# Four-deep ring for the centring stage of phase 1, an earlier start of centring, and batch-norm statistics aggregated in two parts

A Trainium2 kernel in raw Bass, reviewed for correctness before it was run.

## The reference

~~~python
import numpy as np
import jax
import jax.numpy as jnp
def _softmax(x, axis=-1):
    return jax.nn.softmax(x, axis=axis)
def _gelu(x):
    return jax.nn.gelu(x, approximate=True)
def _silu(x):
    return jax.nn.silu(x)
def _sigmoid(x):
    return jax.nn.sigmoid(x)
def _layernorm(x, axis=-1, eps=1e-05):
    m = jnp.mean(x, axis=axis, keepdims=True)
    v = jnp.var(x, axis=axis, keepdims=True)
    return (x - m) / jnp.sqrt(v + eps)
def _scatter_add(tgt, idx, src, axis=0):
    return tgt.at[idx].add(src)
def _segment_sum(src, seg, n):
    return jax.ops.segment_sum(src, seg, n)
kernel_name = 'mk_metaformer_d1_conv_nchw256_r2_1e14a9'
def setup_inputs(seed: int=0):
    np.random.seed(seed)
    _w = jnp.asarray
    def _rec_inputs():
        import jax
        import jax.numpy as jnp
        _gk = jax.random.key(seed)
        x = -0.0002091 + 1 * jax.random.normal(jax.random.fold_in(_gk, 1), (32, 128, 56, 56), jnp.float32)
        return x
    x = _rec_inputs()
    def _L0_conv_setup():
        import jax, jax.numpy as jnp
        import numpy as np
        EPS = 1e-05
        @jax.custom_vjp
        def sign_a(x):
            return jnp.sign(x)
        def _sign_a_fwd(x):
            return (jnp.sign(x), x)
        def _sign_a_bwd(x, g):
            return (g * (jnp.abs(x) <= 1.0).astype(g.dtype),)
        sign_a.defvjp(_sign_a_fwd, _sign_a_bwd)
        @jax.custom_vjp
        def sign_w(x):
            return jnp.sign(x)
        def _sign_w_fwd(x):
            return (jnp.sign(x), None)
        def _sign_w_bwd(_, g):
            return (g,)
        sign_w.defvjp(_sign_w_fwd, _sign_w_bwd)
        def quant_weight_W2(w):
            wc = jnp.clip(w - jnp.mean(w, axis=1, keepdims=True), -1.0, 1.0)
            alpha = jnp.mean(jnp.abs(wc), axis=(1, 2, 3), keepdims=True)
            return sign_w(wc) * alpha
        key = jax.random.key(seed)
        kx, kw, kb, kg, kbt = jax.random.split(key, 5)
        x = jax.random.normal(kx, (32, 128, 56, 56), jnp.float32)
        w = jax.random.normal(kw, (128, 128, 3, 3), jnp.float32) * 0.05
        b = jax.random.normal(kb, (128,), jnp.float32) * 0.01
        gamma = 1.0 + 0.1 * jax.random.normal(kg, (128,), jnp.float32)
        beta = 0.1 * jax.random.normal(kbt, (128,), jnp.float32)
        return {'x': x, 'w': w, 'b': b, 'gamma': gamma, 'beta': beta}
    _L0_conv_all = _L0_conv_setup()
    _L0_conv_in = {k: v for k, v in _L0_conv_all.items() if k in ('w', 'b', 'gamma', 'beta')}
    del _L0_conv_all
    def _L0_ffn_setup():
        import jax, jax.numpy as jnp
        import numpy as np
        B, S, D = (8, 2048, 128)
        H = 4 * D
        CAPACITY = 0.5
        key = jax.random.key(seed)
        ks = jax.random.split(key, 6)
        x = jax.random.normal(ks[0], (B, S, D), dtype=jnp.float32)
        attention_mask = jnp.zeros((B, 1, 1, S), dtype=jnp.float32)
        wr = jax.random.normal(ks[1], (D, 1), dtype=jnp.float32) * 0.02
        br = jnp.zeros((1,), dtype=jnp.float32)
        w1 = jax.random.normal(ks[2], (D, H), dtype=jnp.float32) * 0.02
        b1 = jnp.zeros((H,), dtype=jnp.float32)
        w2 = jax.random.normal(ks[3], (H, D), dtype=jnp.float32) * 0.02
        b2 = jnp.zeros((D,), dtype=jnp.float32)
        return {'x': x, 'attention_mask': attention_mask, 'wr': wr, 'br': br, 'w1': w1, 'b1': b1, 'w2': w2, 'b2': b2}
    _L0_ffn_all = _L0_ffn_setup()
    _L0_ffn_in = {k: v for k, v in _L0_ffn_all.items() if k in ('attention_mask', 'wr', 'br', 'w1', 'b1', 'w2', 'b2')}
    del _L0_ffn_all
    return {'x': x, 'L0_conv_w': _L0_conv_in['w'], 'L0_conv_b': _L0_conv_in['b'], 'L0_conv_gamma': _L0_conv_in['gamma'], 'L0_conv_beta': _L0_conv_in['beta'], 'L0_ffn_attention_mask': _L0_ffn_in['attention_mask'], 'L0_ffn_wr': _L0_ffn_in['wr'], 'L0_ffn_br': _L0_ffn_in['br'], 'L0_ffn_w1': _L0_ffn_in['w1'], 'L0_ffn_b1': _L0_ffn_in['b1'], 'L0_ffn_w2': _L0_ffn_in['w2'], 'L0_ffn_b2': _L0_ffn_in['b2']}
def reference(x, L0_conv_w, L0_conv_b, L0_conv_gamma, L0_conv_beta, L0_ffn_attention_mask, L0_ffn_wr, L0_ffn_br, L0_ffn_w1, L0_ffn_b1, L0_ffn_w2, L0_ffn_b2):
    import jax
    import jax.numpy as jnp
    def _L0_conv_ref(x, w, b, gamma, beta):
        import jax, jax.numpy as jnp
        import numpy as np
        EPS = 1e-05
        @jax.custom_vjp
        def sign_a(x):
            return jnp.sign(x)
        def _sign_a_fwd(x):
            return (jnp.sign(x), x)
        def _sign_a_bwd(x, g):
            return (g * (jnp.abs(x) <= 1.0).astype(g.dtype),)
        sign_a.defvjp(_sign_a_fwd, _sign_a_bwd)
        @jax.custom_vjp
        def sign_w(x):
            return jnp.sign(x)
        def _sign_w_fwd(x):
            return (jnp.sign(x), None)
        def _sign_w_bwd(_, g):
            return (g,)
        sign_w.defvjp(_sign_w_fwd, _sign_w_bwd)
        def quant_weight_W2(w):
            wc = jnp.clip(w - jnp.mean(w, axis=1, keepdims=True), -1.0, 1.0)
            alpha = jnp.mean(jnp.abs(wc), axis=(1, 2, 3), keepdims=True)
            return sign_w(wc) * alpha
        xa = sign_a(x)
        wq = quant_weight_W2(w)
        y = jax.lax.conv_general_dilated(xa, wq, window_strides=(1, 1), padding=[(1, 1), (1, 1)], dimension_numbers=('NCHW', 'OIHW', 'NCHW'))
        y = y + b[None, :, None, None]
        mean = jnp.mean(y, axis=(0, 2, 3), keepdims=True)
        var = jnp.var(y, axis=(0, 2, 3), keepdims=True)
        y = (y - mean) * jax.lax.rsqrt(var + EPS)
        y = y * gamma[None, :, None, None] + beta[None, :, None, None]
        return jax.nn.relu(y)
    def _L0_ffn_ref(x, attention_mask, wr, br, w1, b1, w2, b2):
        import jax, jax.numpy as jnp
        import numpy as np
        B, S, D = (8, 2048, 128)
        H = 4 * D
        CAPACITY = 0.5
        b, s, d = x.shape
        weights = (jnp.einsum('bsd,do->bso', x, wr) + br)[..., 0]
        k = max(1, int(CAPACITY * s))
        kk = k - 1 if k > 1 else 1
        _, idx = jax.lax.top_k(weights, k)
        sel_idx = idx[:, :kk]
        sel = jnp.take_along_axis(x, sel_idx[:, :, None], axis=1)
        h = jax.nn.gelu(jnp.einsum('bkd,dh->bkh', sel, w1) + b1)
        y = jnp.einsum('bkh,hd->bkd', h, w2) + b2
        w_sel = jnp.take_along_axis(weights, sel_idx, axis=1)
        y = y * w_sel[..., None]
        batch_idx = jnp.arange(b)[:, None]
        processed = jnp.zeros_like(x).at[batch_idx, sel_idx].set(y)
        return processed + x
    def _gn(v, G=32, eps=1e-05):
        B_, C_, H_, W_ = v.shape
        g = v.reshape(B_, G, C_ // G, H_, W_)
        m = jnp.mean(g, axis=(2, 3, 4), keepdims=True)
        s = jnp.var(g, axis=(2, 3, 4), keepdims=True)
        return ((g - m) / jnp.sqrt(s + eps)).reshape(v.shape)
    def _ln_c(v, eps=1e-06):
        m = jnp.mean(v, axis=1, keepdims=True)
        s = jnp.var(v, axis=1, keepdims=True)
        return (v - m) / jnp.sqrt(s + eps)
    def _ln_t(v, eps=1e-05):
        m = jnp.mean(v, axis=-1, keepdims=True)
        s = jnp.var(v, axis=-1, keepdims=True)
        return (v - m) / jnp.sqrt(s + eps)
    def _to_tokens(v):
        B_, C_, H_, W_ = v.shape
        return v.reshape(B_, C_, H_ * W_).transpose(0, 2, 1)
    def _from_tokens(t, like):
        B_, C_, H_, W_ = like.shape
        return t.transpose(0, 2, 1).reshape(B_, C_, H_, W_)
    x = x + _L0_conv_ref(_ln_c(x), L0_conv_w, L0_conv_b, L0_conv_gamma, L0_conv_beta)
    t = _to_tokens(x)
    t = t + _L0_ffn_ref(_ln_t(t), L0_ffn_attention_mask, L0_ffn_wr, L0_ffn_br, L0_ffn_w1, L0_ffn_b1, L0_ffn_w2, L0_ffn_b2)
    x = _from_tokens(t, x)
    return x
_drawn_inputs = setup_inputs
def setup_inputs(seed=0):
    import zlib
    import numpy as np
    out = dict(_drawn_inputs(seed))
    spreads = {'L0_ffn_b1': (0.0, 0.8), 'L0_ffn_b2': (0.0, 0.8)}
    factors = {'L0_conv_b': 8.0, 'L0_ffn_wr': 8.0, 'L0_ffn_w1': 8.0, 'L0_ffn_w2': 8.0}
    for name, (base, spread) in spreads.items():
        noise = np.random.default_rng([zlib.crc32(name.encode()), seed]).standard_normal(out[name].shape)
        drawn = base * np.exp(spread * noise) if base else spread * noise
        out[name] = jnp.asarray(drawn.astype(out[name].dtype))
    for name, factor in factors.items():
        out[name] = (out[name] * factor).astype(out[name].dtype)
    return out
~~~

## The kernel before

This version passed the check below.

Parts that the change does not touch are left out, as marked.

~~~python
import numpy as np
import concourse.bass as bass
from concourse import mybir
from contextlib import ExitStack
C = 128
SIDE = 56
TOK = SIDE * SIDE
ROWS = 8
T = ROWS * SIDE
NCH = TOK // T
TAPS = 9
PAD = SIDE + 2
TILE = 112
NT = TOK // TILE
TPG = T // TILE
HID = 512
NB = HID // C
TOP = max(1, int(0.5 * TOK)) - 1
HALF = (NCH + 1) // 2
CAND = 16
COLS = 32
NQ = C // COLS
SUB = C // CAND
SLEN = TOK // SUB
ROUNDS = 8
MR_ROWS, MR_COLS = 98, 32
EPS = 1e-5
PIECES = 3
T_SCALE = 1024.0
W_TOP = 2.0 ** 14
K_ID, K_CEN, K_STRI, K_TRIU, K_ONES, K_CAND, K_CIDX, K_MHALF, K_END = (
    0, 128, 256, 384, 416, 544, 560, 561, 561 + NT)
def constants():
    t = np.zeros((C, K_END), np.float32)
    p, q = np.arange(C)[:, None], np.arange(C)[None, :]
    t[:, K_ID:K_ID + C] = p == q
    t[:, K_CEN:K_CEN + C] = (p == q) - 1.0 / C
# ... lines 38 to 42 left out
    t[:, K_MHALF:K_END] = -0.5
    return t
POS = 2 * NB * NCH
RELU_AT = [9, 10, 21, 29, 34, 42, 50]
TRANSPOSE_AT = [1, 3, 4, 5, 9, 10, 11]
VAR_AT = 11
STAT_AT = 23
NORM_AT = [31, 39, 51, 54, 63, 72, 74]
BASE_AT = [35, 42, 54, 58, 65, 74, 83]
ROUTER_AT = [26]
COUNT_AT = [36, 39, 43, 46, 50, 53, 56, 61]
MASK_AT = 67
SCAN_AT = 68
OUT_AT = [25, 28, 31, 34, 38, 44, 49]
GATE_OUT_AT = 17
ROWS_AT = 24
def block_kernel(nc, consts, x_in, cw_in, cb_in, gamma_in, beta_in, wr_in, br_in, w1_in, b1_in,
# ... lines 60 to 62 left out
    ALU = mybir.AluOpType
    ACT = mybir.ActivationFunctionType
    AX = mybir.AxisListType
    x_v = x_in.rearrange("b c h w -> (b c) (h w)")
    out_v = out.rearrange("b c h w -> (b c) (h w)")
    y_dram = nc.dram_tensor("y_int", [n_img * C, TOK], f16).ap()
    g_dram = nc.dram_tensor("gate_row", [n_img, TOK], f32).ap()
    w_dram = nc.dram_tensor("w_row", [n_img, TOK], f32).ap()
    with ExitStack() as ctx:
        def sb(name, shape, dt):
            return ctx.enter_context(nc.sbuf_tensor(name, shape, dt))
        def sem(name):
            return ctx.enter_context(nc.semaphore(name))
        kt = sb("kt", [C, K_END], f32)
        ident = kt[:, K_ID:K_ID + C]
        centre_r = sb("centre_r", [C, C], f32r)
        ones_b = sb("ones_b", [C, C], bf16)
        cwT = sb("cwT", [C, TAPS, C], bf16)
        w1_h = sb("w1_h", [C, HID], f16)
        w1_l = sb("w1_l", [C, HID], f16)
# ... lines 83 to 88 left out
        wsel_l = sb("wsel_l", [C, 2 * COLS], f16)
        wr_s = sb("wr_s", [C, 1], f32)
        norms = sb("norms", [C, 2], f32)
        roots = sb("roots", [C, 2], f32)
        up = sb("up", [C, 2], f32)
        undo = sb("undo", [C, 2], f32)
        sm = sb("sm", [C, 32], f32)
        (bound, abs_sum, bn_ve, bn_r, mean_y, bias_d) = (sm[:, i:i + 1] for i in range(6))
        half = sm[:, 6:8]
        squares = sm[:, 8:10]
        wmean = sm[:, 16:16 + TAPS]
        bn_mv = sm[:, 26:28]
        ident_b = sb("ident_b", [C, C], bf16)
        steps = sb("steps", [C, ROUNDS], f32)
        candc = sb("candc", [C, ROUNDS], f32)
        neg_b = sb("neg_b", [C, 1], f32)
        cand0 = sb("cand0", [C, 1], f32)
        alpha = sb("alpha", [C, 1], f32)
        bn_s = sb("bn_s", [C, 1], f32)
        bn_t = sb("bn_t", [C, 1], f32)
        xb = [sb(f"xb{b}", [C, TOK], f32) for b in range(2)]
        y16 = [sb(f"y16{b}", [C, TOK], f16) for b in range(2)]
        base = [sb(f"base{b}", [C, TOK], f32) for b in range(2)]
        yo = [sb(f"yo{b}", [C, TOK], f32) for b in range(2)]
        th = sb("th", [C, TOK], f16)
        tl = sb("tl", [C, TOK], f16)
        sg = [yo[b][:, 0:PAD * PAD // 2].bitcast(bf16).rearrange("p (r w) -> p r w", w=PAD) for b in range(2)]
        bnst = base[0][:, 0:n_img * NCH * 6].rearrange("p (g s) -> p g s", s=6)
        xh = [sb(f"xh{b}", [C, T], f32r) for b in range(2)]
        xl = [sb(f"xl{b}", [C, T], f32r) for b in range(2)]
        zr = [sb(f"zr{b}", [C, T], f32) for b in range(2)]
        ur = [sb(f"ur{b}", [C, T], f32) for b in range(2)]
        tr = [sb(f"tr{b}", [C, T], f32) for b in range(2)]
        hs = [sb(f"hs{b}", [C, NB, T], f32) for b in range(2)]
        cw, cwc = (o[:, TOK - C * TAPS:TOK] for o in yo)
        cwa = base[1][:, 0:C * TAPS]
        cws = base[1][:, C * TAPS:C * TAPS * 3 // 2].bitcast(bf16).rearrange("o (t i) -> o t i", i=C)
        w1_f = base[1][:, 2 * C * TAPS:2 * C * TAPS + HID]
        rows = sb("rows", [C, TOK], bf16)
        st = sb("st", [TILE, NT, 6], f32)
        stw = sb("stw", [TILE, 6, NT], f32)
        rm = sb("rm", [TILE, 2, NT], f32)
# ... lines 131 to 134 left out
        junk = sb("junk", [C, SLEN], bf16)
        wk = sb("wk", [MR_ROWS, MR_COLS], f32)
        mk = sb("mk", [MR_ROWS, 8, MR_COLS], f32)
        gate_all = sb("gate_all", [C, TOK], f32)
        et = sb("et", [MR_COLS, MR_ROWS], f32)
        srch = sb("srch", [C, 8], f32)
        lo_c, cand_c, rowg_c, rowe_c, off_c, idx_c = (srch[:, i:i + 1] for i in range(6))
        cnt_c = sb("cnt_c", [C, 1], f16)
        cand_sel = sb("cand_sel", [C, CAND - 1], f16)
        reached = sb("reached", [C, CAND - 1], f32)
        ps = ctx.enter_context(nc.psum_tensor("ps", [C, 8, 512], f32))
        H_BANK, Y_BANK, T_BANK, BC0, BC1 = 0, 4, 5, 6, 7
        CEN_BANK, CONV_BANK = 0, 2
        ties_sb = mk[:, 2, :]
        cnt_ps = ps[:, T_BANK, 0:CAND - 1]
        off_ps = ps[0:MR_ROWS, T_BANK, T:T + 1]
        cw_loaded = sem("cw_loaded")
        kt_loaded = sem("kt_loaded")
        x0_begun = sem("x0_begun")
        params_in = sem("params_in")
        prep = sem("prep")
        prep_pool = sem("prep_pool")
        squares_ready = sem("squares_ready")
        squares_summed = sem("squares_summed")
        bound_ready = sem("bound_ready")
        bound_rooted = sem("bound_rooted")
        cw_centred = sem("cw_centred")
        abs_summed = sem("abs_summed")
        cw_signed = sem("cw_signed")
        cw_transposed = sem("cw_transposed")
        tables_ready = sem("tables_ready")
        var_bn_ready = sem("var_bn_ready")
        bn_rooted = sem("bn_rooted")
        cw_ready = sem("cw_ready")
        border_clear = sem("border_clear")
        x_in_s = [sem(f"x_in{b}") for b in range(2)]
        xh_ready = sem("xh_ready")
        split_ready = sem("split_ready")
        centred = sem("centred")
# ... lines 174 to 221 left out
        def wait_count(eng, semaphore, value):
            if not (isinstance(value, int) and value <= 0):
                eng.wait_ge(semaphore, value)
        def pairs(eng, body, first, last, lo, hi):
            for n in range(lo, first):
                body(n, n % 2)
            turns = (last - first) // 2
            with eng.Fori(0, turns) as k:
                body(k * 2 + first, first % 2)
                body(k * 2 + (first + 1), (first + 1) % 2)
            for n in range(first + 2 * turns, hi):
                body(n, n % 2)
        def is_int(n):
            return isinstance(n, int)
        def has(n, low=0, high=n_img):
            return not is_int(n) or low <= n < high
        def cut(t, c, size=T):
            return t[:, c * size:(c + 1) * size]
        LOW_PART_AT = [p + 1 for p in NORM_AT]
        def due(table, shift, n, b, pos):
            steps = [table] if is_int(table) else table
            found = []
            for at, m, mb in ((pos, n + shift, (b + shift) % 2), (pos + POS, n + shift - 1, (b + shift + 1) % 2)):
                if at in steps and has(m):
                    found.append((m, mb, steps.index(at)))
            return found
        def done(table, shift, n, pos):
            steps = [table] if is_int(table) else table
            if is_int(n):
                return sum((m - shift) * POS + p < n * POS + pos for m in range(n_img) for p in steps)
            return (n + shift) * len(steps) + (sum(p < pos for p in steps) - sum(p - POS >= pos for p in steps))
        MASK_STEPS = 5
        PART = (slice(0, HALF * T), slice(HALF * T, TOK))
        P1 = (1, n_img - 1)
        P2 = (3, n_img - 3)
        block = ctx.enter_context(nc.Block())
        @block.sync
        def _(sp):
            sp.dma_start(cw, cw_in.rearrange("o i h w -> o (i h w)")).then_inc(cw_loaded, 16)
            sp.dma_start(xb[0][:, 0:HALF * T], x_v[0:C, 0:HALF * T]).then_inc(x0_begun, 16)
            sp.dma_start(xb[0][:, HALF * T:TOK], x_v[0:C, HALF * T:TOK]).then_inc(x_in_s[0], 16)
            sp.dma_start(xb[1][:, :], x_v[C:2 * C, :]).then_inc(x_in_s[1], 16)
            sp.dma_start(w1_f, w1_in).then_inc(params_in, 16)
            sp.dma_start(w2_c[:, :, :], w2_in.rearrange("(n p) d -> p n d", p=C)).then_inc(params_in, 16)
# ... lines 266 to 272 left out
            def load_x(n, b, part):
                sp.dma_start(xb[b][:, PART[part]], x_v[bass.ds(n * C, C), PART[part]]).then_inc(xy_in[b][part], 16)
            def load_y(n, b, part):
                sp.dma_start(y16[b][:, PART[part]], y_dram[bass.ds(n * C, C), PART[part]]
                             ).then_inc(xy_in[b][part], 16)
            def phase1(n, b):
                sp.wait_ge(split_ready, (n + 1) * NCH)
                if has(n + 2):
                    sp.dma_start(xb[b][:, :], x_v[bass.ds((n + 2) * C, C), :]).then_inc(x_in_s[b], 16)
                else:
                    for part in range(2):
# ... lines 284 to 287 left out
            for b in range(2):
                sp.wait_ge(y_saved[b], 16 * (n_img // 2))
                sp.wait_ge(bn_taken, (n_img - 1 + b) * NCH)
                for part in range(2):
                    load_y(b, b, part)
# ... lines 293 to 329 left out
            for b in range(2):
                sp.wait_ge(out_saved[b], 32 * (n_img // 2))
        @block.gpsimd
        def _(pool):
# ... lines 334 to 341 left out
            def residual(n, b, c):
                pool.wait_ge(relu_ready, n * NCH + c + 1)
                nc.gpsimd.tensor_tensor(cut(xb[b], c), cut(xb[b], c), zr[(b + c) % 2][:, :],
                                        ALU.add).then_inc(x1_ready, 1)
            def low_part(n, b, c):
                pool.wait_ge(th_ready, n * NCH + c + 1)
                nc.gpsimd.tensor_tensor(cut(tl, c), tr[(b + c) % 2][:, :], cut(th, c),
                                        ALU.subtract).then_inc(tl_ready, 1)
            def add_base(m, b, c):
                g = m * NCH + c
                pool.wait_ge(gated, g + 1)
                pool.wait_ge(base_ready, g + 1)
                nc.gpsimd.tensor_tensor(cut(yo[b], c), cut(yo[b], c), cut(base[b], c),
                                        ALU.add).then_inc(out_ready, 1)
            def phase2(n, b):
                for pos in range(POS):
# ... lines 358 to 363 left out
                    for m, mb, c in due(LOW_PART_AT, 1, n, b, pos):
                        if has(m - 1):
                            pool.wait_ge(h_done, ((m - 1) * NCH + c + 1) * NB)
                            pool.wait_ge(w_done, m)
                        low_part(m, mb, c)
                    for m, mb, c in due([p + 1 for p in OUT_AT], -1, n, b, pos):
                        add_base(m, mb, c)
            pairs(pool, phase2, *P2, -2, n_img + 1)
        @block.scalar
        def _(act):
            act.dma_start(kt[:, :], consts).then_inc(kt_loaded, 16)
            act.wait_ge(cw_centred, 1)
            nc.scalar.activation(cwa, cwc, ACT.Abs, accum_out=abs_sum).then_inc(abs_summed, 1)
            nc.scalar.activation(cws, cwc.rearrange("o (i t) -> o t i", t=TAPS),
                                 ACT.Sign).then_inc(cw_signed, 1)
            for t in range(TAPS):
                act.wait_ge(cw_transposed, t + 1)
                nc.scalar.activation(cwT[:, t, :], ps[:, t % 2, 0:C // 2].bitcast(bf16),
                                     ACT.Copy).then_inc(cw_ready, 1)
            def sign(n, b, c):
                g = n * NCH + c
                act.wait_ge(centred, g + 1)
                if c == 0:
                    if has(n - 2):
                        act.wait_ge(conv_done, (n - 1) * NCH)
                    if is_int(n) and n < 2:
                        act.wait_ge(border_clear, n + 1)
                bank = CEN_BANK + (b + c) % 2
                nc.scalar.activation(sg[b][:, 1 + c * ROWS:1 + (c + 1) * ROWS, 1:1 + SIDE],
                                     ps[:, bank, 0:T].rearrange("p (r w) -> p r w", w=SIDE),
                                     ACT.Sign).then_inc(signed, 1)
            for c in range(NCH):
                sign(0, 0, c)
            def phase1(n, b):
                for c in range(NCH):
                    act.wait_ge(conv_done, n * NCH + c + 1)
                    if c == 0 and has(n - 2):
                        act.wait_ge(y_saved[b], (n - b) * 8)
                        act.wait_ge(bn_taken, (n - 1) * NCH)
                    nc.scalar.activation(cut(y16[b], c), ps[:, CONV_BANK + (b + c) % 2, 0:T],
                                         ACT.Copy).then_inc(y_copied, 1)
                    if has(n + 1):
                        sign(n + 1, 1 - b, c)
            pairs(act, phase1, 3, n_img - 1, 0, n_img)
            act.wait_ge(coef_ready, 2)
            def phase2(n, b):
                for pos in range(POS):
                    slot, j = divmod(pos, 2 * NB)
                    if j < NB and has(n):
                        g = n * NCH + slot
                        act.wait_ge(h_done, g * NB + j + 1)
                        if j == 0:
                            wait_count(act, y_done, g - 1)
                        nc.scalar.activation(hs[(b + slot) % 2][:, j, :], ps[:, H_BANK + j, 0:T],
                                             ACT.Gelu_apprx_tanh, bias=b1c[:, j:j + 1],
                                             scale=undo[:, 1:2]).then_inc(h_ready, 1)
                    if j == 2 * NB - 1 and (has(n) and slot > 0 or slot == 0 and has(n - 1)):
                        c = (slot - 1) % NCH
                        m, mb = (n, b) if slot > 0 else (n - 1, 1 - b)
                        act.wait_ge(y_done, m * NCH + c + 1)
                        if c == 0 and has(m - 2):
                            act.wait_ge(out_saved[mb], (m - mb) * 16)
                        nc.scalar.activation(cut(yo[mb], c), ps[:, Y_BANK, 0:T], ACT.Identity,
                                             bias=b2_c).then_inc(y_taken, 1)
                    for m, mb, _ in due(ROWS_AT, 1, n, b, pos):
# ... lines 429 to 439 left out
                    for m, mb, c in due(RELU_AT, 2, n, b, pos):
                        if c in (0, HALF):
                            act.wait_ge(xy_in[mb][c // HALF], (m - mb) * 16 + 32)
                        wait_count(act, x1_ready, m * NCH + c - 1)
                        nc.scalar.activation(zr[(mb + c) % 2][:, :], cut(y16[mb], c), ACT.Relu,
                                             bias=bn_t[:, :], scale=bn_s[:, :]).then_inc(relu_ready, 1)
                    for m, mb, c in due(LOW_PART_AT, 1, n, b, pos):
# ... lines 447 to 449 left out
                        act.wait_ge(t_ready, m * NCH + c + 1)
                        nc.scalar.activation(cut(th, c), tr[(mb + c) % 2][:, :], ACT.Copy).then_inc(th_ready, 1)
            pairs(act, phase2, *P2, -2, n_img + 1)
        @block.vector
        def _(dve):
            done = [0]
            def link(ins):
                done[0] += 1
                ins.then_inc(prep, 1)
                dve.wait_ge(prep, done[0])
            V = nc.vector
            dve.wait_ge(kt_loaded, 16)
            V.tensor_copy(ident_b[:, :], ident).then_inc(tables_ready, 1)
            V.tensor_copy(centre_r[:, :], kt[:, K_CEN:K_CEN + C]).then_inc(tables_ready, 1)
            def split(n, b, c):
                g = n * NCH + c
                if is_int(n) and n == 0:
                    if c in (0, HALF):
                        dve.wait_ge(x_in_s[0] if c else x0_begun, 16)
                elif c == 0:
                    dve.wait_ge(x_in_s[b], (n - b) * 8 + 16)
                wait_count(dve, centred, g - 1)
                V.tensor_copy(xh[(b + c) % 2][:, :], cut(xb[b], c)).then_inc(xh_ready, 1)
            def split_low(n, b, c):
                dve.wait_ge(xh_ready, n * NCH + c + 1)
                V.tensor_tensor(xl[(b + c) % 2][:, :], cut(xb[b], c), xh[(b + c) % 2][:, :].bitcast(f32),
                                ALU.subtract).then_inc(split_ready, 1)
            dve.wait_ge(cw_loaded, 16)
            link(V.tensor_reduce(wmean, cw.rearrange("o (i t) -> o t i", t=TAPS), AX.X, ALU.add))
            link(V.tensor_scalar(wmean, wmean, 1.0 / C, None, ALU.mult))
            cw3 = cw.rearrange("o (i t) -> o i t", t=TAPS)
            cwc3 = cwc.rearrange("o (i t) -> o i t", t=TAPS)
            for t in range(TAPS):
                last = V.tensor_scalar(cwc3[:, :, t], cw3[:, :, t], wmean[:, t:t + 1], -1.0, ALU.subtract, ALU.max)
            link(last)
            V.tensor_scalar(cwc, cwc, 1.0, None, ALU.min).then_inc(cw_centred, 1)
            for c in range(NCH):
                split(0, 0, c)
                split_low(0, 0, c)
            def batch_stats(n, b, c):
                g = n * NCH + c
                dve.wait_ge(y_copied, g + 1)
                V.bn_stats(bnst[:, bass.ds(g, 1), :], cut(y16[b], c)).then_inc(bn_taken, 1)
            def phase1(n, b):
                for c in range(NCH):
                    if has(n + 1):
# ... lines 496 to 507 left out
            link(V.tensor_tensor(w1_s[:, :], w1_f, w1_f, ALU.mult))
            V.tensor_reduce(squares[:, 1:2], w1_s[:, :], AX.X, ALU.add).then_inc(squares_ready, 1)
            phase1(1, 1)
            dve.wait_ge(squares_summed, 1)
            link(V.tensor_scalar(norms[:, :], ps[:, BC0, 0:2], float(C), 1e-30, ALU.mult, ALU.add))
            V.tensor_scalar(norms[:, 1:2], norms[:, 1:2], 1.0 / C, None, ALU.mult).then_inc(bound_ready, 1)
            phase1(2, 0)
            dve.wait_ge(bound_rooted, 1)
            link(V.tensor_scalar(undo[:, :].bitcast(i32), roots[:, :].bitcast(i32), 0x7F800000, None,
                                 ALU.bitwise_and))
            link(V.tensor_scalar(undo[:, :], undo[:, :], 1.0 / W_TOP, None, ALU.mult))
            link(V.reciprocal(up[:, :], undo[:, :]))
            V.tensor_scalar(undo[:, :], undo[:, :], 1.0 / T_SCALE, None, ALU.mult)
            V.tensor_scalar(w1_s[:, :], w1_f, up[:, 1:2], None, ALU.mult)
            link(V.tensor_scalar(wr_s[:, :], wr_c, up[:, 0:1], None, ALU.mult))
            dve.wait_ge(prep_pool, 2)
            V.tensor_copy(w1_h[:, :], w1_s[:, :])
            link(V.tensor_copy(wsel_h[:, COLS:COLS + 1], wr_s[:, :]))
            V.tensor_tensor(w1_l[:, :], w1_s[:, :], w1_h[:, :], ALU.subtract)
            link(V.tensor_tensor(wsel_l[:, COLS:COLS + 1], wr_s[:, :], wsel_h[:, COLS:COLS + 1], ALU.subtract))
            link(V.scalar_tensor_tensor(lo_c, br_c, -1.0, br_c, ALU.mult, ALU.max))
            link(V.tensor_tensor(bound, roots[:, 0:1], lo_c, ALU.add))
            link(V.tensor_scalar(bound.bitcast(i32), bound.bitcast(i32), 0x7F800000, None, ALU.bitwise_and))
            link(V.tensor_scalar(neg_b[:, :], bound, -2.0, None, ALU.mult))
            for r in range(ROUNDS):
                last = V.tensor_scalar(steps[:, r:r + 1], neg_b[:, :], -2.0 / CAND ** (r + 1), None, ALU.mult)
            link(last)
            link(V.tensor_scalar(candc[:, :], steps[:, :], kt[:, K_CIDX:K_CIDX + 1], None, ALU.mult))
            link(V.tensor_tensor(cand0[:, :], neg_b[:, :], candc[:, 0:1], ALU.add))
            pairs(dve, phase1, 3, n_img - 1, 3, n_img)
            batch_stats(n_img - 1, (n_img - 1) % 2, NCH - 1)
            dve.wait_ge(bn_taken, n_img * NCH)
            link(V.bn_aggr(bn_mv, bnst[:, :, :]))
            dve.wait_ge(abs_summed, 1)
            link(V.tensor_scalar(alpha[:, :], abs_sum, 1.0 / (C * TAPS), None, ALU.mult))
            link(V.scalar_tensor_tensor(mean_y, bn_mv[:, 0:1], alpha[:, :], cb_c, ALU.mult, ALU.add))
            link(V.tensor_scalar(bn_ve, bn_mv[:, 1:2], alpha[:, :], alpha[:, :], ALU.mult, ALU.mult))
            V.tensor_scalar(bn_ve, bn_ve, EPS, None, ALU.add).then_inc(var_bn_ready, 1)
            link(V.tensor_tensor(bias_d, cb_c, mean_y, ALU.subtract))
            dve.wait_ge(bn_rooted, 1)
            link(V.tensor_tensor(bn_r, bn_r, gamma_c, ALU.mult))
            V.tensor_tensor(bn_s[:, :], bn_r, alpha[:, :], ALU.mult).then_inc(coef_ready, 1)
            V.scalar_tensor_tensor(bn_t[:, :], bias_d, bn_r, beta_c, ALU.mult, ALU.add).then_inc(coef_ready, 1)
            def tile_stats(m, c):
                dve.wait_ge(transposed, m * NCH + c + 1)
                for i in range(TPG):
                    last = V.bn_stats(st[:, c * TPG + i, :], ps[0:TILE, BC0 + c % 2, i * C:(i + 1) * C])
                last.then_inc(stats_taken, 1)
            STAT_STEPS = 6
# ... lines 557 to 560 left out
            def token_variance(m):
                dve.wait_ge(stats_taken, (m + 1) * NCH)
                V.tensor_tensor(mean2, st[:, :, 1], st[:, :, 4], ALU.add)
                link_stat(V.tensor_tensor(dif, st[:, :, 1], st[:, :, 4], ALU.subtract), m, 1)
                V.tensor_tensor(m2sum, st[:, :, 2], st[:, :, 5], ALU.add)
                link_stat(V.tensor_tensor(sq, dif, dif, ALU.mult), m, 2)
                link_stat(V.scalar_tensor_tensor(var_c, sq, C / 4.0, m2sum, ALU.mult, ALU.add), m, 3)
                V.tensor_scalar(ve_c, var_c, 1.0 / C / T_SCALE ** 2, EPS / T_SCALE ** 2, ALU.mult,
                                ALU.add).then_inc(var_ready, 1)
            def mean_over_std(m):
                dve.wait_ge(rstd_ready, m + 1)
                V.scalar_tensor_tensor(rm[:, 1, :], mean2, 0.5, rm[:, 0, :], ALU.mult, ALU.mult).then_inc(mr_ready, 1)
            def split_stats(m):
                dve.wait_ge(stat_rows, m + 1)
# ... lines 575 to 577 left out
                link_stat(V.tensor_copy(rms[:, 1, :, :], rrest[:, :, :]), m, 6)
                V.tensor_tensor(rms[:, 2, :, :], rrest[:, :, :], rms[:, 1, :, :], ALU.subtract).then_inc(rms_ready, 1)
            def scale_tokens(m, b, c):
                g = m * NCH + c
                ring = (b + c) % 2
                dve.wait_ge(bc_stats, 2 * g + 1)
                V.tensor_tensor(ur[ring][:, :], cut(xb[b], c), ps[:, BC0, 0:T], ALU.mult).then_inc(u_ready, 1)
            def centre_tokens(m, b, c):
                g = m * NCH + c
# ... lines 587 to 590 left out
                wait_count(dve, tl_ready, g - 1)
                V.tensor_tensor(tr[ring][:, :], ur[ring][:, :], ps[:, BC1, 0:T], ALU.subtract).then_inc(t_ready, 1)
            def token_base(m, b, c):
                g = m * NCH + c
# ... lines 595 to 598 left out
                V.scalar_tensor_tensor(cut(base[b], c), tr[ring][:, :], 1.0 / T_SCALE, cut(xb[b], c), ALU.mult,
                                       ALU.add).then_inc(base_ready, 1)
            def take_router(n):
                dve.wait_ge(w_done, n + 1)
                if has(n - 1):
                    dve.wait_ge(w_saved, n * 32)
                V.tensor_scalar(wrow[:, :], ps[:, T_BANK, 0:T], undo[:, 0:1], br_c,
                                ALU.mult, ALU.add).then_inc(w_taken, 1)
            SEARCH_STEPS = 3 * ROUNDS - 1
            def count_above(n, r):
# ... lines 609 to 612 left out
                with nc.allow_low_precision(reason="integers up to SLEN"):
                    V.tensor_scalar(junk[:, :], wse[:, :], cand0[:, :] if r == 0 else cand_c, None, ALU.is_ge,
                                    ALU.add, accum_out=cnt_c[:, :]).then_inc(part_counts, 1)
            def choose(n, r):
                dve.wait_ge(counts_summed, n * ROUNDS + r + 1)
                V.tensor_scalar(reached[:, :], cnt_ps, float(TOP), None, ALU.is_ge, ALU.add,
                                accum_out=idx_c).then_inc(search_step, 1)
            def raise_end(n, r):
                dve.wait_ge(search_step, n * SEARCH_STEPS + 3 * r + 1)
                V.tensor_scalar(lo_c, idx_c, steps[:, r:r + 1], neg_b[:, :] if r == 0 else lo_c,
                                ALU.mult, ALU.add).then_inc(search_step, 1)
            def next_candidate(n, r):
                dve.wait_ge(search_step, n * SEARCH_STEPS + 3 * r + 2)
                if r + 1 < ROUNDS:
                    V.tensor_scalar(cand_c, lo_c, candc[:, r + 1:r + 2], None, ALU.add).then_inc(search_step, 1)
            above, at_least, ties, keep, chosen, gate = (mk[:, i, :] for i in range(6))
            R = slice(0, MR_ROWS)
# ... lines 630 to 632 left out
            def find_ties(n):
# ... lines 634 to 638 left out
                V.tensor_reduce(rowg_c[R, :], above, AX.X, ALU.add)
                V.tensor_reduce(rowe_c[R, :], ties, AX.X, ALU.add).then_inc(ties_ready, 1)
            def copy_ties(n):
                dve.wait_ge(ties_t, n + 1)
                V.tensor_copy(et[:, :], ps[0:MR_COLS, T_BANK, 0:MR_ROWS])
                V.tensor_copy(off_c[R, :], off_ps).then_inc(ties_copied, 1)
            def gates(n):
# ... lines 646 to 651 left out
                if has(n - 1):
                    dve.wait_ge(gate_saved, n * 16)
                V.tensor_tensor(gate, chosen, wk[:, :], ALU.mult).then_inc(gate_ready, 1)
            def apply_gate(m, b, c):
                g = m * NCH + c
                dve.wait_ge(gate_in[c // HALF], (m + 1) * 16)
                dve.wait_ge(y_taken, g + 1)
                V.tensor_tensor(cut(yo[b], c), cut(yo[b], c), cut(gate_all, c), ALU.mult).then_inc(gated, 1)
            def phase2(n, b):
                for pos in range(POS):
# ... lines 662 to 690 left out
                        split_stats(m)
                    for m, mb, c in due(BASE_AT, 1, *at):
                        token_base(m, mb, c)
                    for m, mb, r in rounds:
                        if r + 1 < ROUNDS:
                            count_above(m, r + 1)
                        else:
                            find_ties(m)
            pairs(dve, phase2, *P2, -1, n_img + 1)
        @block.tensor
        def _(pe):
            M = nc.tensor.matmul
            pe.wait_ge(tables_ready, 2)
            pe.wait_ge(cw_signed, 1)
            for t in range(TAPS):
                wait_count(pe, cw_ready, t - 1)
                nc.tensor.transpose(ps[:, t % 2, 0:C // 2].bitcast(bf16), cws[:, t, :],
                                    ident_b[:, :]).then_inc(cw_transposed, 1)
            pe.wait_ge(cw_ready, TAPS)
            def centre(n, b, c):
                g = n * NCH + c
                pe.wait_ge(split_ready, g + 1)
                wait_count(pe, signed, g - 1)
                bank = ps[:, CEN_BANK + (b + c) % 2, 0:T]
                M(bank, centre_r[:, :], xh[(b + c) % 2][:, :], start=True, stop=False)
                M(bank, centre_r[:, :], xl[(b + c) % 2][:, :], start=False, stop=True).then_inc(centred, 1)
            def conv(n, b, c):
                g = n * NCH + c
                pe.wait_ge(signed, n * NCH + min(c + 2, NCH))
                wait_count(pe, y_copied, g - 1)
                bank = ps[:, CONV_BANK + (b + c) % 2, 0:T].rearrange("p (r w) -> p r w", w=SIDE)
                for t in range(TAPS):
                    dy, dx = divmod(t, 3)
                    last = M(bank, cwT[:, t, :], sg[b][:, c * ROWS + dy:c * ROWS + dy + ROWS, dx:dx + SIDE],
                             start=t == 0, stop=t == TAPS - 1)
                last.then_inc(conv_done, 1)
            for c in range(NCH):
                centre(0, 0, c)
            def phase1(n, b):
                for c in range(NCH):
                    conv(n, b, c)
                    if has(n + 1):
                        centre(n + 1, 1 - b, c)
            phase1(0, 0)
            pe.wait_ge(squares_ready, 1)
            M(ps[:, BC0, 0:2], kt[:, K_ONES:K_ONES + C], squares, start=True, stop=True).then_inc(squares_summed, 1)
            pairs(pe, phase1, *P1, 1, n_img)
            pe.wait_ge(y_copied, n_img * NCH)
            pe.wait_ge(bn_taken, n_img * NCH)
            def transposes(m, b, c, n, pos):
                pe.wait_ge(x1_ready, m * NCH + c + 1)
                wait_count(pe, t_ready if c % 2 else u_ready, done(NORM_AT, 1, n, pos))
                if c > 1:
                    pe.wait_ge(stats_taken, m * NCH + c - 1)
                for i in range(TPG):
                    lo = c * T + i * TILE
                    last = nc.tensor.transpose(ps[0:TILE, BC0 + c % 2, i * C:(i + 1) * C], xb[b][:, lo:lo + TILE], ident)
                last.then_inc(transposed, 1)
            def router(n, b, part):
                chunks = range(part * NQ, min(NCH, (part + 1) * NQ))
                pe.wait_ge(tl_ready, n * NCH + chunks[-1] + 1)
                if part == 0 and has(n - 1):
                    pe.wait_ge(mask_step, (n - 1) * MASK_STEPS + 3)
                for i, (w, t) in enumerate(((wsel_h, th), (wsel_h, tl), (wsel_l, th))):
                    for q, c in enumerate(chunks):
                        last = M(ps[q * COLS:(q + 1) * COLS, T_BANK, 0:T], w[:, COLS - part:2 * COLS - part], cut(t, c),
                                 start=part == 0 and i == 0, stop=c + NQ >= NCH and i == 2)
                if part == 1:
# ... lines 759 to 766 left out
            def spread_stats(m, b, c, n, pos):
# ... lines 768 to 772 left out
                wait_count(pe, rms_ready, done(STAT_AT, 1, n, pos + 1))
                M(ps[:, BC0, 0:T], ones_b[0:PIECES, :], cut(rows[0:PIECES, :], c), start=True, stop=True).then_inc(bc_stats, 1)
                wait_count(pe, t_ready, g)
                M(ps[:, BC1, 0:T], ones_b[32:32 + PIECES, :], cut(rows[32:32 + PIECES, :], c), start=True, stop=True).then_inc(bc_stats, 1)
            def hidden(n, b, c, j):
                g = n * NCH + c
# ... lines 779 to 784 left out
                M(bank, w1_h[:, blk], cut(tl, c), start=False, stop=False)
                M(bank, w1_l[:, blk], cut(th, c), start=False, stop=True).then_inc(h_done, 1)
            def output(n, b, c, j):
                g = n * NCH + c
# ... lines 789 to 796 left out
            def sum_counts(n, r):
# ... lines 798 to 800 left out
                M(cnt_ps, cnt_c[:, :].to_broadcast([C, C]), cand_sel[:, :], start=True,
                  stop=True).then_inc(counts_summed, 1)
            def transpose_ties(n):
                pe.wait_ge(ties_ready, n + 1)
                R = slice(0, MR_ROWS)
                nc.tensor.transpose(ps[0:MR_COLS, T_BANK, 0:MR_ROWS], ties_sb, ident[R, R])
                M(off_ps, kt[R, K_ONES:K_ONES + MR_ROWS], rowg_c[R, :], start=True, stop=False)
                M(off_ps, kt[R, K_STRI:K_STRI + MR_ROWS], rowe_c[R, :], start=False, stop=True).then_inc(ties_t, 1)
            def scan_ties(n):
                pe.wait_ge(ties_copied, n + 1)
                M(ps[0:MR_ROWS, T_BANK, C:C + MR_COLS], et[:, :], kt[0:MR_COLS, K_TRIU:K_TRIU + MR_COLS],
                  start=True, stop=True).then_inc(ties_scanned, 1)
            def phase2(n, b):
                for pos in range(POS):
# ... lines 815 to 838 left out
N_PARAMS = 12
_INS = ["x", "L0_conv_w", "L0_conv_b", "L0_conv_gamma", "L0_conv_beta", "L0_ffn_wr", "L0_ffn_br",
        "L0_ffn_w1", "L0_ffn_b1", "L0_ffn_w2", "L0_ffn_b2"]
def kernel(**inputs):
# ... lines 843 to 848 left out
    args = [nc.dram_tensor(name, a.shape, mybir.dt.from_np(a.dtype), kind="ExternalInput").ap()
            for name, a in arrays.items()]
    shape = arrays["x"].shape
    args.append(nc.dram_tensor("result", shape, mybir.dt.float32, kind="ExternalOutput").ap())
# ... lines 853 to 856 left out
~~~

## The change

The change deepens the centring pipeline of phase 1 from two slots to four, in SBUF (`xh`, `xl`) and in PSUM (`CEN_BANKS = (0, 1, 4, 5)`), so that TensorE, ScalarE and VectorE wait on each other less. The next image's chunks are centred and signed in pairs through `newly_due`, and `ring_free` gives the count at which a slot may be used again. At the start, centring of image 0 begins before the weight transposes, which move to the conv banks, and the absolute-value pass over the weights moves off the critical path. The batch statistics of the first 30 images are aggregated before the last image's phase, and the two parts are merged by the usual formula for mean and variance.

~~~diff
--- before.py
+++ after.py
@@ -16,8 +16,9 @@
 HID = 512
 NB = HID // C
 TOP = max(1, int(0.5 * TOK)) - 1
 HALF = (NCH + 1) // 2
+RING = 4
 CAND = 16
 COLS = 32
 NQ = C // COLS
 SUB = C // CAND
@@ -97,8 +98,10 @@
         half = sm[:, 6:8]
         squares = sm[:, 8:10]
         wmean = sm[:, 16:16 + TAPS]
         bn_mv = sm[:, 26:28]
+        bn_early, bn_late, bn_apart = sm[:, 10:12], sm[:, 12:14], sm[:, 14:15]
+        EARLY = n_img - 2
         ident_b = sb("ident_b", [C, C], bf16)
         steps = sb("steps", [C, ROUNDS], f32)
         candc = sb("candc", [C, ROUNDS], f32)
         neg_b = sb("neg_b", [C, 1], f32)
@@ -113,10 +116,10 @@
         th = sb("th", [C, TOK], f16)
         tl = sb("tl", [C, TOK], f16)
         sg = [yo[b][:, 0:PAD * PAD // 2].bitcast(bf16).rearrange("p (r w) -> p r w", w=PAD) for b in range(2)]
         bnst = base[0][:, 0:n_img * NCH * 6].rearrange("p (g s) -> p g s", s=6)
-        xh = [sb(f"xh{b}", [C, T], f32r) for b in range(2)]
-        xl = [sb(f"xl{b}", [C, T], f32r) for b in range(2)]
+        xh = [sb(f"xh{q}", [C, T], f32r) for q in range(RING)]
+        xl = [sb(f"xl{q}", [C, T], f32r) for q in range(RING)]
         zr = [sb(f"zr{b}", [C, T], f32) for b in range(2)]
         ur = [sb(f"ur{b}", [C, T], f32) for b in range(2)]
         tr = [sb(f"tr{b}", [C, T], f32) for b in range(2)]
         hs = [sb(f"hs{b}", [C, NB, T], f32) for b in range(2)]
@@ -143,9 +146,9 @@
         cand_sel = sb("cand_sel", [C, CAND - 1], f16)
         reached = sb("reached", [C, CAND - 1], f32)
         ps = ctx.enter_context(nc.psum_tensor("ps", [C, 8, 512], f32))
         H_BANK, Y_BANK, T_BANK, BC0, BC1 = 0, 4, 5, 6, 7
-        CEN_BANK, CONV_BANK = 0, 2
+        CEN_BANKS, CONV_BANK = (0, 1, 4, 5), 2
         ties_sb = mk[:, 2, :]
         cnt_ps = ps[:, T_BANK, 0:CAND - 1]
         off_ps = ps[0:MR_ROWS, T_BANK, T:T + 1]
         cw_loaded = sem("cw_loaded")
@@ -230,8 +233,14 @@
                 body(k * 2 + first, first % 2)
                 body(k * 2 + (first + 1), (first + 1) % 2)
             for n in range(first + 2 * turns, hi):
                 body(n, n % 2)
+        def newly_due(c):
+            return (c - 1, c) if c % 2 else (c,) if c == NCH - 1 else ()
+        def ring_free(n, c):
+            if c >= RING:
+                return n * NCH + c - RING + 1
+            return (n - 1) * NCH + (c + RING if c + RING < NCH else c) + 1
         def is_int(n):
             return isinstance(n, int)
         def has(n, low=0, high=n_img):
             return not is_int(n) or low <= n < high
@@ -372,14 +381,13 @@
         @block.scalar
         def _(act):
             act.dma_start(kt[:, :], consts).then_inc(kt_loaded, 16)
             act.wait_ge(cw_centred, 1)
-            nc.scalar.activation(cwa, cwc, ACT.Abs, accum_out=abs_sum).then_inc(abs_summed, 1)
             nc.scalar.activation(cws, cwc.rearrange("o (i t) -> o t i", t=TAPS),
                                  ACT.Sign).then_inc(cw_signed, 1)
             for t in range(TAPS):
                 act.wait_ge(cw_transposed, t + 1)
-                nc.scalar.activation(cwT[:, t, :], ps[:, t % 2, 0:C // 2].bitcast(bf16),
+                nc.scalar.activation(cwT[:, t, :], ps[:, CONV_BANK + t % 2, 0:C // 2].bitcast(bf16),
                                      ACT.Copy).then_inc(cw_ready, 1)
             def sign(n, b, c):
                 g = n * NCH + c
                 act.wait_ge(centred, g + 1)
@@ -387,24 +395,28 @@
                     if has(n - 2):
                         act.wait_ge(conv_done, (n - 1) * NCH)
                     if is_int(n) and n < 2:
                         act.wait_ge(border_clear, n + 1)
-                bank = CEN_BANK + (b + c) % 2
+                bank = CEN_BANKS[c % RING]
                 nc.scalar.activation(sg[b][:, 1 + c * ROWS:1 + (c + 1) * ROWS, 1:1 + SIDE],
                                      ps[:, bank, 0:T].rearrange("p (r w) -> p r w", w=SIDE),
                                      ACT.Sign).then_inc(signed, 1)
-            for c in range(NCH):
+            for c in range(RING):
                 sign(0, 0, c)
+            nc.scalar.activation(cwa, cwc, ACT.Abs, accum_out=abs_sum).then_inc(abs_summed, 1)
             def phase1(n, b):
                 for c in range(NCH):
                     act.wait_ge(conv_done, n * NCH + c + 1)
                     if c == 0 and has(n - 2):
                         act.wait_ge(y_saved[b], (n - b) * 8)
                         act.wait_ge(bn_taken, (n - 1) * NCH)
                     nc.scalar.activation(cut(y16[b], c), ps[:, CONV_BANK + (b + c) % 2, 0:T],
                                          ACT.Copy).then_inc(y_copied, 1)
+                    if is_int(n) and n == 0 and c + RING < NCH:
+                        sign(0, 0, c + RING)
                     if has(n + 1):
-                        sign(n + 1, 1 - b, c)
+                        for k in newly_due(c):
+                            sign(n + 1, 1 - b, k)
             pairs(act, phase1, 3, n_img - 1, 0, n_img)
             act.wait_ge(coef_ready, 2)
             def phase2(n, b):
                 for pos in range(POS):
@@ -461,19 +473,18 @@
             dve.wait_ge(kt_loaded, 16)
             V.tensor_copy(ident_b[:, :], ident).then_inc(tables_ready, 1)
             V.tensor_copy(centre_r[:, :], kt[:, K_CEN:K_CEN + C]).then_inc(tables_ready, 1)
             def split(n, b, c):
-                g = n * NCH + c
                 if is_int(n) and n == 0:
                     if c in (0, HALF):
                         dve.wait_ge(x_in_s[0] if c else x0_begun, 16)
                 elif c == 0:
                     dve.wait_ge(x_in_s[b], (n - b) * 8 + 16)
-                wait_count(dve, centred, g - 1)
-                V.tensor_copy(xh[(b + c) % 2][:, :], cut(xb[b], c)).then_inc(xh_ready, 1)
+                wait_count(dve, centred, ring_free(n, c))
+                V.tensor_copy(xh[c % RING][:, :], cut(xb[b], c)).then_inc(xh_ready, 1)
             def split_low(n, b, c):
                 dve.wait_ge(xh_ready, n * NCH + c + 1)
-                V.tensor_tensor(xl[(b + c) % 2][:, :], cut(xb[b], c), xh[(b + c) % 2][:, :].bitcast(f32),
+                V.tensor_tensor(xl[c % RING][:, :], cut(xb[b], c), xh[c % RING][:, :].bitcast(f32),
                                 ALU.subtract).then_inc(split_ready, 1)
             dve.wait_ge(cw_loaded, 16)
             link(V.tensor_reduce(wmean, cw.rearrange("o (i t) -> o t i", t=TAPS), AX.X, ALU.add))
             link(V.tensor_scalar(wmean, wmean, 1.0 / C, None, ALU.mult))
@@ -533,12 +544,22 @@
                 last = V.tensor_scalar(steps[:, r:r + 1], neg_b[:, :], -2.0 / CAND ** (r + 1), None, ALU.mult)
             link(last)
             link(V.tensor_scalar(candc[:, :], steps[:, :], kt[:, K_CIDX:K_CIDX + 1], None, ALU.mult))
             link(V.tensor_tensor(cand0[:, :], neg_b[:, :], candc[:, 0:1], ALU.add))
-            pairs(dve, phase1, 3, n_img - 1, 3, n_img)
+            pairs(dve, phase1, 3, n_img - 1, 3, n_img - 1)
+            dve.wait_ge(bn_taken, EARLY * NCH)
+            V.bn_aggr(bn_early, bnst[:, 0:EARLY * NCH, :])
+            phase1(n_img - 1, (n_img - 1) % 2)
             batch_stats(n_img - 1, (n_img - 1) % 2, NCH - 1)
             dve.wait_ge(bn_taken, n_img * NCH)
-            link(V.bn_aggr(bn_mv, bnst[:, :, :]))
+            link(V.bn_aggr(bn_late, bnst[:, EARLY * NCH:n_img * NCH, :]))
+            share = EARLY / n_img
+            link(V.tensor_tensor(bn_apart, bn_early[:, 0:1], bn_late[:, 0:1], ALU.subtract))
+            V.scalar_tensor_tensor(bn_mv[:, 0:1], bn_apart, share, bn_late[:, 0:1], ALU.mult, ALU.add)
+            link(V.scalar_tensor_tensor(bn_apart, bn_apart, share, bn_apart, ALU.mult, ALU.mult))
+            V.tensor_scalar(bn_early[:, 1:2], bn_early[:, 1:2], share, None, ALU.mult)
+            link(V.tensor_tensor(bn_late[:, 1:2], bn_late[:, 1:2], bn_apart, ALU.add))
+            link(V.scalar_tensor_tensor(bn_mv[:, 1:2], bn_late[:, 1:2], 1.0 - share, bn_early[:, 1:2], ALU.mult, ALU.add))
             dve.wait_ge(abs_summed, 1)
             link(V.tensor_scalar(alpha[:, :], abs_sum, 1.0 / (C * TAPS), None, ALU.mult))
             link(V.scalar_tensor_tensor(mean_y, bn_mv[:, 0:1], alpha[:, :], cb_c, ALU.mult, ALU.add))
             link(V.tensor_scalar(bn_ve, bn_mv[:, 1:2], alpha[:, :], alpha[:, :], ALU.mult, ALU.mult))
@@ -699,22 +720,15 @@
             pairs(dve, phase2, *P2, -1, n_img + 1)
         @block.tensor
         def _(pe):
             M = nc.tensor.matmul
-            pe.wait_ge(tables_ready, 2)
-            pe.wait_ge(cw_signed, 1)
-            for t in range(TAPS):
-                wait_count(pe, cw_ready, t - 1)
-                nc.tensor.transpose(ps[:, t % 2, 0:C // 2].bitcast(bf16), cws[:, t, :],
-                                    ident_b[:, :]).then_inc(cw_transposed, 1)
-            pe.wait_ge(cw_ready, TAPS)
             def centre(n, b, c):
                 g = n * NCH + c
                 pe.wait_ge(split_ready, g + 1)
-                wait_count(pe, signed, g - 1)
-                bank = ps[:, CEN_BANK + (b + c) % 2, 0:T]
-                M(bank, centre_r[:, :], xh[(b + c) % 2][:, :], start=True, stop=False)
-                M(bank, centre_r[:, :], xl[(b + c) % 2][:, :], start=False, stop=True).then_inc(centred, 1)
+                wait_count(pe, signed, ring_free(n, c))
+                bank = ps[:, CEN_BANKS[c % RING], 0:T]
+                M(bank, centre_r[:, :], xh[c % RING][:, :], start=True, stop=False)
+                M(bank, centre_r[:, :], xl[c % RING][:, :], start=False, stop=True).then_inc(centred, 1)
             def conv(n, b, c):
                 g = n * NCH + c
                 pe.wait_ge(signed, n * NCH + min(c + 2, NCH))
                 wait_count(pe, y_copied, g - 1)
@@ -723,15 +737,27 @@
                     dy, dx = divmod(t, 3)
                     last = M(bank, cwT[:, t, :], sg[b][:, c * ROWS + dy:c * ROWS + dy + ROWS, dx:dx + SIDE],
                              start=t == 0, stop=t == TAPS - 1)
                 last.then_inc(conv_done, 1)
-            for c in range(NCH):
+            pe.wait_ge(tables_ready, 2)
+            for c in range(2):
+                centre(0, 0, c)
+            pe.wait_ge(cw_signed, 1)
+            for t in range(TAPS):
+                wait_count(pe, cw_ready, t - 1)
+                nc.tensor.transpose(ps[:, CONV_BANK + t % 2, 0:C // 2].bitcast(bf16), cws[:, t, :],
+                                    ident_b[:, :]).then_inc(cw_transposed, 1)
+            pe.wait_ge(cw_ready, TAPS)
+            for c in range(2, RING):
                 centre(0, 0, c)
             def phase1(n, b):
                 for c in range(NCH):
                     conv(n, b, c)
+                    if is_int(n) and n == 0 and c + RING < NCH:
+                        centre(0, 0, c + RING)
                     if has(n + 1):
-                        centre(n + 1, 1 - b, c)
+                        for k in newly_due(c):
+                            centre(n + 1, 1 - b, k)
             phase1(0, 0)
             pe.wait_ge(squares_ready, 1)
             M(ps[:, BC0, 0:2], kt[:, K_ONES:K_ONES + C], squares, start=True, stop=True).then_inc(squares_summed, 1)
             pairs(pe, phase1, *P1, 1, n_img)
~~~

## The check

The check is the build for the chip, then a run in the instruction-level simulator with its race detector on. The run must end, and the outputs must be finite and agree with the reference within bounds. The ways it can end:

A. it passes
B. a data race: two accesses to the same memory (SBUF, PSUM or DRAM) that nothing orders, a PSUM bank conflict among them
C. a semaphore race: a wait that different increments can meet, or an increment or clear that is not ordered with a wait and can change what the wait sees
D. deadlock or hang: instructions wait on each other for ever, whether the build finds the cycle, the simulator stops, or the run times out
E. NaN or inf turns up in an output or on the way
F. wrong values: finite, but they differ from the reference by more than the check allows
G. a read of memory that was never written or still holds another tile's data, or an access out of bounds
H. the build refuses the kernel: no space, an operand or instruction that the hardware rules do not allow, or a check of the builder such as low-precision accumulation
I. the chip stops the program with an error

## The review, before the run

Sizes: NCH = 7, RING = 4, n_img = 32. Chunk c uses slot `c % RING`, so chunk 6 shares slot 2 (bank 4, `xh[2]`, `xl[2]`) with chunk 2.

**Order of the centring counts (highest risk).** `centred`, `signed` and `split_ready` are compared with `g + 1` or `ring_free(n, c)`. Both mean "chunk g is done" only if chunks finish in the order of g.

For n ≥ 1, TensorE emits (n+1,0),(n+1,1) after conv 1, (2,3) after conv 3, (4,5) after conv 5 and 6 after conv 6. That order is right.

Image 0 also has `centre(0, 0, c + RING)`. In `phase1(0, 0)`:
- c=0 emits (0,4).
- c=1 emits (0,5), then (1,0) and (1,1), because `newly_due(1)` is (0, 1).
- c=2 emits (0,6).

The seventh increment of `centred` is therefore (1,0), the eighth is (1,1) and the ninth is (0,6). ScalarE has the same order, so the seventh `signed` is (1,0) and the ninth is (0,6).

**`xh[2]` and `xl[2]`.** VectorE's `split(1, 1, 2)` waits for `ring_free(1, 2)` = 0·7 + 6 + 1 = 7, which is meant to be (0,6). The count reaches 7 when (1,0) is centred. VectorE may then overwrite slot 2 while TensorE still has centre(1,1), the nine matmuls of conv(0,2) and centre(0,6) ahead of it.

Nothing else orders the pair:
- centre(0,6) waits for `split_ready` ≥ 7 and `signed` ≥ 3.
- conv(0,2) waits for `signed` ≥ 4 and `y_copied` ≥ 1.
- centre(1,1) waits for `split_ready` ≥ 9, which `split_low(1,1)` meets if each chunk's split and split_low follow each other. The body of VectorE's `phase1` is partly hidden.

The write and the read of `xh[2]` are unordered. In the likely timing the write lands first, so centre(0,6) would read image 1's chunk 2.

**PSUM bank 4.** centre(1,2) waits for `signed` ≥ 7, met by sign(1,0). sign(0,6), which reads bank 4, comes only after sign(1,1) and copy(0,2) on ScalarE. conv(0,3) waits for `signed` ≥ 5 and `y_copied` ≥ 2, and neither covers it. This is a second unordered pair, a TensorE write against a ScalarE read. The Trainium skill's PSUM page says such accesses to one bank and quadrant are not arbitrated.

**Deadlock.** None found at the start. sign(1,0) needs eight centres and centre(1,1) needs only `signed` ≥ 6, which is sign(0,5). sign(1,1) needs nine centres, and centre(0,6) does not depend on it. VectorE's split(0,6) needs `centred` ≥ 3, and the weight path to centre(0,2) needs nothing further from VectorE.

**conv(0,5).** Its `signed` ≥ 7 does not prove sign(0,6). However, `y_copied` ≥ 4 follows sign(0,6) in ScalarE's order, so it is safe.

**Steady state.** The counts agree again from 9 onward. `ring_free` names the right earlier user: c=0,1,2 map to the previous image's 4,5,6, and c=3 maps to 3.

**Weight transposes.** Banks 2 and 3 are drained before conv by `pe.wait_ge(cw_ready, TAPS)`. Safe.

**Phase 2 reuse of banks 4 and 5.** TensorE waits for `y_copied` ≥ 224, after every sign on ScalarE. Safe.

**Late Abs.** `cwc` begins at column 1984 and `sg` ends at 1682. VectorE still waits for `abs_summed`. Safe.

**Batch statistics.** `bn_taken` ≥ 210 covers images 0–29, and about 216 have been issued by then. `sm` columns 10–14 are free. `bn_early` precedes a linked instruction. The merge equals s·ve + (1−s)·vl + s(1−s)·d². Safe.

**Space.** The four extra tiles cost 7,168 bytes per partition. The visible tiles total roughly 171 KB against about 208 KiB. Safe.

Least trust: `phase1(0, 0)` on TensorE, where image 1's first chunks overtake chunk 6 of image 0.

Chances: A 3%, B 87%, C 2%, D 2%, E 0.5%, F 4%, G 0.5%, H 0.5%, I 0.5%.

Forecast: B

## The result

The version failed with a data race.

~~~text
RaceCondition: Single-core race (core 0)
READ(xh2) without proper synchronization with prior op WRITE(xh2) which is DVE instruction #34, but this READ is only synchronized with DVE instructions through #32.
Prior Instruction I-2688 : DVE TensorCopy wait:S[centred]>=7 out=[dt.float32r@xh2_set:[[448, 128], [1, 448]]] in=[dt.float32@xb1_set+896:[[3136, 128], [1, 448]]]  update:S[xh_ready]++1
Current Instruction I-5456 :  PE Matmult wait:S[signed]>=3 out=[dt.float32@ps_set+2048:[[4096, 128], [1, 448]]] in=[dt.float32r@xh2_set:[[448, 128], [1, 448]], dt.float32r@centre_r_set:[[128, 128], [1, 128]]] start_tensor_calc=True stop_tensor_calc=False tile_size=(128, 128) tile_position=(0, 0) 
~~~

## The repair

A later version passed the same check. Against the failing version:

~~~diff
--- before.py
+++ after.py
@@ -405,20 +405,21 @@
             nc.scalar.activation(cwa, cwc, ACT.Abs, accum_out=abs_sum).then_inc(abs_summed, 1)
             def phase1(n, b):
                 for c in range(NCH):
                     act.wait_ge(conv_done, n * NCH + c + 1)
                     if c == 0 and has(n - 2):
                         act.wait_ge(y_saved[b], (n - b) * 8)
                         act.wait_ge(bn_taken, (n - 1) * NCH)
                     nc.scalar.activation(cut(y16[b], c), ps[:, CONV_BANK + (b + c) % 2, 0:T],
                                          ACT.Copy).then_inc(y_copied, 1)
-                    if is_int(n) and n == 0 and c + RING < NCH:
-                        sign(0, 0, c + RING)
+                    if is_int(n) and n == 0 and c < 2:
+                        for k in (range(RING, NCH - 1), range(NCH - 1, NCH))[c]:
+                            sign(0, 0, k)
                     if has(n + 1):
                         for k in newly_due(c):
                             sign(n + 1, 1 - b, k)
             pairs(act, phase1, 3, n_img - 1, 0, n_img)
             act.wait_ge(coef_ready, 2)
             def phase2(n, b):
                 for pos in range(POS):
                     slot, j = divmod(pos, 2 * NB)
                     if j < NB and has(n):
@@ -746,20 +747,21 @@
                 wait_count(pe, cw_ready, t - 1)
                 nc.tensor.transpose(ps[:, CONV_BANK + t % 2, 0:C // 2].bitcast(bf16), cws[:, t, :],
                                     ident_b[:, :]).then_inc(cw_transposed, 1)
             pe.wait_ge(cw_ready, TAPS)
             for c in range(2, RING):
                 centre(0, 0, c)
             def phase1(n, b):
                 for c in range(NCH):
                     conv(n, b, c)
-                    if is_int(n) and n == 0 and c + RING < NCH:
-                        centre(0, 0, c + RING)
+                    if is_int(n) and n == 0 and c < 2:
+                        for k in (range(RING, NCH - 1), range(NCH - 1, NCH))[c]:
+                            centre(0, 0, k)
                     if has(n + 1):
                         for k in newly_due(c):
                             centre(n + 1, 1 - b, k)
             phase1(0, 0)
             pe.wait_ge(squares_ready, 1)
             M(ps[:, BC0, 0:2], kt[:, K_ONES:K_ONES + C], squares, start=True, stop=True).then_inc(squares_summed, 1)
             pairs(pe, phase1, *P1, 1, n_img)
             pe.wait_ge(y_copied, n_img * NCH)
             pe.wait_ge(bn_taken, n_img * NCH)
~~~

## Which parts matter

Each of these was run through the same check:

- only the part of the repair at lines 414 to 415 (from `if is_int(n) and n == 0 and c + RING < NCH:`) of the failing version: failed with a data race, as before
- only the part of the repair at lines 755 to 756 (from `if is_int(n) and n == 0 and c + RING < NCH:`) of the failing version: failed with a data race ("PsumBankConflict: PSUM bank conflict (core 0): Activation READ(ps) and the earlier PE WRITE(ps) both use PSUM bank 4, partitions 0-31, and nothing orders them: the earlier instruction is PE instruction #65 and engine Activation is only synchronized with PE instructions through #54. Two engines may not access one 2048-byte PSUM bank within the same 32-partition quadrant at the same time, reads included and whether or not their bytes overlap (here partitions 0-127 on PE and 0-127 on Activation): the bank is one single-ported RAM per partition and the hardw")

## Why

**The fault.** The waits use counts as if chunks finish in the order of `g = n * NCH + c`. In the failing version's `phase1(0, 0)` they do not. After conv(0,1), TensorE runs `centre(0, 0, c + RING)` for chunk 5. It then runs the chunks of `newly_due(1)`, which are chunks 0 and 1 of image 1. Chunk 6 of image 0 comes only at c = 2. So the seventh increment of `centred` is (1,0), the eighth is (1,1) and the ninth is (0,6). ScalarE emits `signed` in the same order.

**The tool's message.** The prior instruction reads `xb1_set+896`. Since 896 = 2·448, this is chunk 2 of image 1, copied into slot 2 by `split(1, 1, 2)`. Its wait is `ring_free(1, 2)` = 0·7 + 6 + 1 = 7, printed as `wait:S[centred]>=7`. The seven was meant to prove that (0,6), the earlier user of `xh[2]`, had been centred. It is met by (1,0).

The current instruction writes `ps_set+2048`, which is bank 4 at 512 elements per bank, and waits for `signed` ≥ 3. That is `ring_free(0, 6)` = 6 − 4 + 1, so it is the first matmul of centre(0,6). It should read image 0's chunk 6, but the copy of image 1's chunk 2 into the same tile already stands before it. No wait orders the two.

**The repair.** The table `(range(RING, NCH - 1), range(NCH - 1, NCH))[c]` runs chunks 4 and 5 at c = 0 and chunk 6 at c = 1, before `newly_due(1)`. The order becomes (0,4), (0,5), (0,6), (1,0), (1,1). Count 7 then means (0,6) on both `centred` and `signed`, so the waits, which are unchanged, say what they were written to say. This is a cure, not a silencing.

**Which half does what.** The TensorE hunk orders `xh[2]` and `xl[2]`. Bank 4 needs the ScalarE hunk as well. The runs show that both are needed.

With the ScalarE hunk alone the run failed "as before". TensorE's order is still wrong, so count 7 of `centred` is still (1,0).

With the TensorE hunk alone the SBUF race no longer came first, and bank 4 did. TensorE's instructions count out as follows, numbered from one:
- centre(0,0) and centre(0,1) end at 4.
- Nine transposes end at 13.
- centre(0,2) and centre(0,3) end at 17.
- conv 0 ends at 26.
- centre(0,4) and centre(0,5) end at 30.
- conv 1 ends at 39.
- centre(0,6) ends at 41.
- centre(1,0) and centre(1,1) end at 45.
- conv 2 ends at 54.
- conv 3 ends at 63.
- centre(1,2) ends at 65.

The #65 of the message is thus the second matmul of centre(1,2) into bank 4. The #54 is the end of conv 2, which ScalarE had waited for before copy(0,2). The read is sign(0,6), which follows that copy. centre(1,2) was let through by `signed` ≥ 7, and sign(1,0) had met that.

**Not at fault.** The four-slot tiles, the `CEN_BANKS` layout, the moved transposes and Abs pass, and the split batch statistics all stand unchanged in the passing version.

**Not settled.** The exact text of the ScalarE-only failure is not printed. The DVE numbers #32 and #34 cannot be counted out, because part of VectorE's `phase1` is left out. The values the failing version would have produced were not run.

## On a chip

Yes, by the code: the count of 7 can be met early on a chip as well, so centre(0,6) could multiply image 1's chunk 2 and give wrong signs for the last rows of image 0. The unordered pair on bank 4 could also overwrite data before it is read or, if the accesses overlap in time, raise a collision error with wrong data, by the Trainium skill's PSUM page. No run on a chip is shown.

## The review in hindsight

The forecast and the cause were right. The deciding step was writing out the order of increments in `phase1(0, 0)` instead of trusting `g + 1`: "The seventh increment of `centred` is therefore (1,0), the eighth is (1,1) and the ninth is (0,6)." Putting that beside `ring_free(1, 2)` = 7 named the two instructions the tool later printed, down to the `signed` ≥ 3 wait of centre(0,6).

The review then listed the waits on centre(0,6) and the main ones on conv(0,2) and centre(1,1) before it, and found that none covers the slot, as far as the printed lines show. It also found the second pair, centre(1,2) against sign(0,6) on bank 4. The run with only the TensorE hunk confirmed that pair.

The note on `split_ready` ≥ 9 rested on VectorE lines that are left out, and the review said so. No real flaw shows in the chain that led to the forecast.

## What to carry to other kernels

When a wait compares a count with an index, such as `g + 1`, write out the order in which each engine really makes the increments, above all in a prologue or first trip that mixes two images. Where a count frees a ring slot, check that the count cannot be reached before the slot's own last user is done, or find another wait that orders the two. If one order has to change, change it on every engine whose counts are read that way: here either half of the repair alone still raced.
